# Placement of the two third-layer output products among the next trip's first-layer tiles on the tensor engine, in the feed-forward phases

A Trainium2 kernel in raw Bass, reviewed for correctness before it was run.

## The reference

~~~python
import numpy as np
import jax
import jax.numpy as jnp
def _softmax(x, axis=-1):
    return jax.nn.softmax(x, axis=axis)
def _gelu(x):
    return jax.nn.gelu(x, approximate=True)
def _silu(x):
    return jax.nn.silu(x)
def _sigmoid(x):
    return jax.nn.sigmoid(x)
def _layernorm(x, axis=-1, eps=1e-05):
    m = jnp.mean(x, axis=axis, keepdims=True)
    v = jnp.var(x, axis=axis, keepdims=True)
    return (x - m) / jnp.sqrt(v + eps)
def _scatter_add(tgt, idx, src, axis=0):
    return tgt.at[idx].add(src)
def _segment_sum(src, seg, n):
    return jax.ops.segment_sum(src, seg, n)
kernel_name = 'mk_macaron_d1_jaxref_r8_c2b3c5'
def setup_inputs(seed: int=0):
    np.random.seed(seed)
    _w = jnp.asarray
    def _L0_attn_setup():
        import jax, jax.numpy as jnp
        import numpy as np
        EMBED_DIM = 128
        NUM_HEADS = 16
        HEAD_DIM = EMBED_DIM // NUM_HEADS
        key = jax.random.key(seed)
        ks = jax.random.split(key, 9)
        B, S, E = (2, 256, EMBED_DIM)
        scale = 1.0 / np.sqrt(E)
        inp = {'x': jax.random.normal(ks[0], (B, S, E), dtype=jnp.float32), 'Wq': jax.random.normal(ks[1], (E, E), dtype=jnp.float32) * scale, 'bq': jnp.zeros((E,), dtype=jnp.float32), 'Wk': jax.random.normal(ks[2], (E, E), dtype=jnp.float32) * scale, 'bk': jnp.zeros((E,), dtype=jnp.float32), 'Wv': jax.random.normal(ks[3], (E, E), dtype=jnp.float32) * scale, 'bv': jnp.zeros((E,), dtype=jnp.float32), 'Wo': jax.random.normal(ks[4], (E, E), dtype=jnp.float32) * scale, 'bo': jnp.zeros((E,), dtype=jnp.float32)}
        return inp
    _L0_attn_in = _L0_attn_setup()
    def _L0_ffn_setup():
        import jax, jax.numpy as jnp
        import numpy as np
        D_IN, D_HID = (128, 512)
        def _ternary(key, shape):
            return jax.random.randint(key, shape, -1, 2).astype(jnp.float32)
        def _tlin(x, w, s):
            return jnp.einsum('bsi,oi->bso', x, w) * s
        key = jax.random.key(seed)
        ks = jax.random.split(key, 12)
        inv = lambda fan: 1.0 / np.sqrt(fan).astype(np.float32)
        return {'x': jax.random.normal(ks[0], (4, 256, D_IN), dtype=jnp.float32), 'w1_w': _ternary(ks[1], (D_HID, D_IN)), 'w1_s': jax.random.uniform(ks[2], (D_HID,), dtype=jnp.float32) * inv(D_IN), 'w2_w': _ternary(ks[3], (D_HID, D_IN)), 'w2_s': jax.random.uniform(ks[4], (D_HID,), dtype=jnp.float32) * inv(D_IN), 'h1_w': _ternary(ks[5], (D_HID, D_HID)), 'h1_s': jax.random.uniform(ks[6], (D_HID,), dtype=jnp.float32) * inv(D_HID), 'h2_w': _ternary(ks[7], (D_HID, D_HID)), 'h2_s': jax.random.uniform(ks[8], (D_HID,), dtype=jnp.float32) * inv(D_HID), 'w3_w': _ternary(ks[9], (D_IN, D_HID)), 'w3_s': jax.random.uniform(ks[10], (D_IN,), dtype=jnp.float32) * inv(D_HID)}
    _L0_ffn_in = _L0_ffn_setup()
    _d = {'L0_attn_x': _L0_attn_in['x'], 'L0_attn_Wq': _L0_attn_in['Wq'], 'L0_attn_bq': _L0_attn_in['bq'], 'L0_attn_Wk': _L0_attn_in['Wk'], 'L0_attn_bk': _L0_attn_in['bk'], 'L0_attn_Wv': _L0_attn_in['Wv'], 'L0_attn_bv': _L0_attn_in['bv'], 'L0_attn_Wo': _L0_attn_in['Wo'], 'L0_attn_bo': _L0_attn_in['bo'], 'L0_ffn_w1_w': _L0_ffn_in['w1_w'], 'L0_ffn_w1_s': _L0_ffn_in['w1_s'], 'L0_ffn_w2_w': _L0_ffn_in['w2_w'], 'L0_ffn_w2_s': _L0_ffn_in['w2_s'], 'L0_ffn_h1_w': _L0_ffn_in['h1_w'], 'L0_ffn_h1_s': _L0_ffn_in['h1_s'], 'L0_ffn_h2_w': _L0_ffn_in['h2_w'], 'L0_ffn_h2_s': _L0_ffn_in['h2_s'], 'L0_ffn_w3_w': _L0_ffn_in['w3_w'], 'L0_ffn_w3_s': _L0_ffn_in['w3_s']}
    _x0 = _d['L0_attn_x']
    _d['L0_attn_x'] = jax.random.normal(jax.random.fold_in(jax.random.key(seed), 1), (16, 256, 128), dtype=_x0.dtype)
    del _x0
    return _d
def reference(L0_attn_x, L0_attn_Wq, L0_attn_bq, L0_attn_Wk, L0_attn_bk, L0_attn_Wv, L0_attn_bv, L0_attn_Wo, L0_attn_bo, L0_ffn_w1_w, L0_ffn_w1_s, L0_ffn_w2_w, L0_ffn_w2_s, L0_ffn_h1_w, L0_ffn_h1_s, L0_ffn_h2_w, L0_ffn_h2_s, L0_ffn_w3_w, L0_ffn_w3_s):
    def _L0_attn_ref(x, Wq, bq, Wk, bk, Wv, bv, Wo, bo):
        import jax, jax.numpy as jnp
        import numpy as np
        EMBED_DIM = 128
        NUM_HEADS = 16
        HEAD_DIM = EMBED_DIM // NUM_HEADS
        B, S, E = x.shape
        H, D = (NUM_HEADS, HEAD_DIM)
        sm_scale = D ** (-0.5)
        def proj(W, b):
            y = jnp.einsum('bse,fe->bsf', x, W) + b
            return y.reshape(B, S, H, D).transpose(0, 2, 1, 3)
        q = proj(Wq, bq)
        k = proj(Wk, bk)
        v = proj(Wv, bv)
        scores = jnp.einsum('bhqd,bhkd->bhqk', q, k) * sm_scale
        attn = jax.nn.softmax(scores, axis=-1)
        o = jnp.einsum('bhqk,bhkd->bhqd', attn, v)
        o = o.transpose(0, 2, 1, 3).reshape(B, S, E)
        return jnp.einsum('bse,fe->bsf', o, Wo) + bo
    def _L0_ffn_ref(x, w1_w, w1_s, w2_w, w2_s, h1_w, h1_s, h2_w, h2_s, w3_w, w3_s):
        import jax, jax.numpy as jnp
        import numpy as np
        D_IN, D_HID = (128, 512)
        def _ternary(key, shape):
            return jax.random.randint(key, shape, -1, 2).astype(jnp.float32)
        def _tlin(x, w, s):
            return jnp.einsum('bsi,oi->bso', x, w) * s
        h = jax.nn.silu(_tlin(x, w1_w, w1_s)) * _tlin(x, w2_w, w2_s)
        h = jax.nn.gelu(_tlin(h, h1_w, h1_s), approximate=False)
        h = jax.nn.gelu(_tlin(h, h2_w, h2_s), approximate=False)
        return _tlin(h, w3_w, w3_s)
    x = L0_attn_x
    x = x + 0.5 * _L0_ffn_ref(_layernorm(x, axis=-1), L0_ffn_w1_w, L0_ffn_w1_s, L0_ffn_w2_w, L0_ffn_w2_s, L0_ffn_h1_w, L0_ffn_h1_s, L0_ffn_h2_w, L0_ffn_h2_s, L0_ffn_w3_w, L0_ffn_w3_s)
    x = x + _L0_attn_ref(_layernorm(x, axis=-1), L0_attn_Wq, L0_attn_bq, L0_attn_Wk, L0_attn_bk, L0_attn_Wv, L0_attn_bv, L0_attn_Wo, L0_attn_bo)
    x = x + 0.5 * _L0_ffn_ref(_layernorm(x, axis=-1), L0_ffn_w1_w, L0_ffn_w1_s, L0_ffn_w2_w, L0_ffn_w2_s, L0_ffn_h1_w, L0_ffn_h1_s, L0_ffn_h2_w, L0_ffn_h2_s, L0_ffn_w3_w, L0_ffn_w3_s)
    return x
_drawn_inputs = setup_inputs
def setup_inputs(seed=0):
    import zlib
    import numpy as np
    out = dict(_drawn_inputs(seed))
    spreads = {'L0_attn_bq': (0.0, 0.1),
     'L0_attn_bk': (0.0, 0.1),
     'L0_attn_bv': (0.0, 0.1),
     'L0_attn_bo': (0.0, 0.1)}
    factors = {}
    for name, (base, spread) in spreads.items():
        noise = np.random.default_rng([zlib.crc32(name.encode()), seed]).standard_normal(out[name].shape)
        drawn = base * np.exp(spread * noise) if base else spread * noise
        out[name] = jnp.asarray(drawn.astype(out[name].dtype))
    for name, factor in factors.items():
        out[name] = (out[name] * factor).astype(out[name].dtype)
    return out
~~~

## The kernel before

This version passed the check below.

Parts that the change does not touch are left out, as marked.

~~~python
from contextlib import ExitStack
import concourse.bass as bass
from concourse import mybir
F32 = mybir.dt.float32
F32R = mybir.dt.float32r
I32 = mybir.dt.int32
ALU = mybir.AluOpType
ACT = mybir.ActivationFunctionType
AX = mybir.AxisListType
P = 128
BANKS = 8
TOK = 512
TT = TOK // P
HT = 4
SLOTS = 4
EPS = 1e-5
RSQRT_MAGIC = 0x5F3759DF
NEWTON = 3
HEADS, HD = 16, 8
PAIRS = HEADS // 2
SEQ = 256
SCALE = HD ** -0.5
VW = HD + 1
VROW = 168
UNITS = 16
GROUPS = 4
SKEW = 8
GATE_BANKS = (0, 1, 4, 0, 1, 4, 0, 1)
UP_BANKS = (2, 3, 5, 2, 3, 5, 2, 3)
A_BANKS = (0, 1, 5) * 4 + (0, 1, 5, 1)
CREDIT = 2
W_CHUNKS = 11
C_W1, C_W2, C_H1, C_H2, C_W3 = 0, 1, 2, 6, 10
W_GROUPS = ((0, 1), (1, 2), (2, 3), (3, 5), (5, 7), (7, 9), (9, 11))
W_RAW = 3
def macaron_kernel(nc, x, w_ffn, w_att, s12, sg, s3, bqk, bv, bo, eye, out):
    NT = x.shape[0] // P
    NB = NT // TT
    NP = NB // 2
    NBATCH = x.shape[0] // SEQ
    NPAIR = NBATCH // 2
    x_t = x.rearrange("(t p) d -> p t d", p=P)
    out_t = out.rearrange("(t p) d -> p t d", p=P)
    qk_scratch = nc.dram_tensor("qk_scratch", (2, 2, 2, 2, 2, HD, PAIRS, SEQ), F32).ap()
    ctx = ExitStack()
    with ctx:
        def sb(name, shape, dt=F32, c=ctx):
            return c.enter_context(nc.sbuf_tensor(name, shape, dt))
        def sem(name):
            return ctx.enter_context(nc.semaphore(name))
        bank = [ctx.enter_context(nc.psum_tensor(f"bank{i}", [P, 512], F32)) for i in range(BANKS)]
        X = sb("X", [P, NT, P])
        WH = sb("WH", [P, W_CHUNKS, 512], F32R)
        WL = sb("WL", [P, W_CHUNKS, 512], F32R)
        WA = sb("WA", [P, 4, P])
        S12 = sb("S12", [P, 2, HT])
        SG = sb("SG", [P, 2, HT])
        S3 = sb("S3", [P, 1])
        S3H = sb("S3H", [P, 1])
        BQK = sb("BQK", [P, 2])
        BV = sb("BV", [P, TT, P])
        BO = sb("BO", [P, P])
        EYE = sb("EYE", [P, P])
        ONES = sb("ONES", [P, 2 * SEQ])
# ... lines 65 to 96 left out
        QA, KA = [None] * 2, [None] * 2
        qk = sb("qk", [P, 4, 2 * SEQ], F32R, att)
        V = [sb(f"V{i}", [P, TT, VROW], F32, att) for i in range(2)]
# ... lines 100 to 182 left out
        N_CONSTS = 3
        N_ATT_CONSTS = 3 + TT
        L2_LAST = HT * 2
        NORMS1 = NP + NPAIR - 1
        XN1 = NB + NPAIR
        L1_TILES = HT * 2
        HID_TILES = HT * 4
        block = ctx.enter_context(nc.Block())
# ... lines 191 to 319 left out
        def _(pool):
# ... lines 321 to 344 left out
            K = 4 * NEWTON - 1
# ... lines 346 to 382 left out
        def _(act):
            A = nc.scalar
# ... lines 385 to 392 left out
            def product_hi(n0, t):
                act.wait_ge(h_full, n0 + t + 1)
                A.activation(act_hi[0][:, t // HT, t % HT, :], silu[:, t % SLOTS, :], ACT.Copy).then_inc(h_hi, 1)
            def layer1(n0, between={}):
                for t in range(L1_TILES):
                    act.wait_ge(gate_mm, n0 + t + 1)
                    wait(act, h_lo, n0 + t - SLOTS + 1)
# ... lines 400 to 405 left out
            def hidden(n0, layer, j, between={}):
                for t in range(HT):
# ... lines 408 to 414 left out
                    if t in between:
                        between[t]()
            def output(n, j):
                act.wait_ge(out_mm, n + 1)
                A.activation(yT[:, j, :], bank[6 + j][:, :], ACT.Copy, scale=S3H[:, 0:1]).then_inc(y_scaled, 1)
# ... lines 420 to 430 left out
            def ffn_phase(f):
                t1, t2, nb = f * NB * HT, f * NP * HID_TILES, f * NB
                def body(i, first=False, more=True):
                    g = t2 + HID_TILES * i
                    into_att = f == 0 and not more
                    before = nb + 2 * i - 2
                    side = {0: lambda: product_hi(t1 + L1_TILES * i, L1_TILES - 1)}
                    if not first:
                        side |= {1: lambda: output(before, 0), 2: lambda: output(before + 1, 1)}
                    hidden(g, 0, 0, side)
                    hidden(g + HT, 0, 1)
                    hidden(g + 2 * HT, 1, 0, {1: lambda: x_to_sbuf(0)} if into_att else {})
                    if into_att:
                        high_q(0)
# ... lines 445 to 449 left out
                    if more:
                        layer1(t1 + L1_TILES * (i + 1))
                    else:
                        output(nb + 2 * i, 0)
                        output(nb + 2 * i + 1, 1)
                if f == 0:
                    weight_hi(0)
# ... lines 457 to 461 left out
                    act.wait_ge(consts_in, 16 * N_CONSTS)
                    layer1(t1, {t: lambda k=t + 4: weight_hi(k) for t in range(3)})
                    act.wait_ge(s3_half, 1)
                else:
                    layer1(t1, {3: lambda: o_to_sbuf(NBATCH - 1)})
                body(0, first=True)
                with act.Fori(1, NP - 1) as i:
# ... lines 469 to 526 left out
        def _(dve):
            D = nc.vector
# ... lines 529 to 541 left out
            def all_lo_max():
                G = len(W_GROUPS)
# ... lines 544 to 586 left out
            def product_lo(n0, t):
                dve.wait_ge(h_hi, n0 + t + 1)
                D.tensor_tensor(act_lo[0][:, t // HT, t % HT, :], silu[:, t % SLOTS, :],
                                act_hi[0][:, t // HT, t % HT, :].bitcast(F32), op=ALU.subtract)\
                    .then_inc(h_lo, 1)
            def layer1(n0, between={}):
                for t in range(L1_TILES):
                    dve.wait_ge(silu_done, n0 + t + 1)
                    dve.wait_ge(up_mm, n0 + t + 1)
# ... lines 596 to 664 left out
            def ffn_phase(f):
                t1, t2, nb, n0 = f * NB * HT, f * NP * HID_TILES, f * NB, f * NORMS1
                def body(i, first=False, more=True):
# ... lines 668 to 677 left out
                    def first_step():
                        product_lo(t1 + L1_TILES * i, L1_TILES - 1)
                        for step in steps[1:2]:
                            step()
# ... lines 682 to 701 left out
                    if more:
                        layer1(t1 + L1_TILES * (i + 1))
                    else:
                        residual(nb + 2 * i, 8 * i, 0)
# ... lines 706 to 709 left out
                if f == 0:
# ... lines 711 to 722 left out
                    D.tensor_scalar(S3H[:, :], S3[:, :], 0.5, None, ALU.mult).then_inc(s3_half, 1)
                    side = {t: lambda k=t + 2: weight_lo_max(k) for t in range(5)}
                    layer1(t1, side | {5: all_lo_max, 6: take_flag})
                    dve.wait_ge(x_rest_in, 16 * (NP - 1))
                    dve.wait_ge(att_in, 16 * N_ATT_CONSTS)
                else:
                    b = NBATCH - 1
                    layer1(t1, {0: lambda: norm_o(b), 1: lambda: scale_o(b), 5: lambda: add_att(b, 2 * b)})
                    dve.wait_ge(bias_added, NBATCH)
                body(0, first=True)
# ... lines 733 to 740 left out
                    if u == 2:
                        if prev2:
                            add_att(b - 2, 2 * b - 4)
                        low_max(b)
                    if u == 3 and norm is not None:
                        n, tile0, width = norm
                        normalise(n, tile0, 0)
                        if width > 4:
                            normalise(n, tile0 + 4, 4)
                    if u == 5 and v_pair is not None:
                        set_v(*v_pair)
                    if u == 8 and ahead is not None:
                        low_qk(ahead, 0)
                    if u == 9 and ahead is not None:
                        low_qk(ahead, 2)
                    if u >= 7:
                        for step in steps[u - 7:u - 6]:
                            step()
                    if u == SKEW + 4 and prev:
                        norm_o(b - 1)
                    if u == SKEW + 5 and prev:
                        scale_o(b - 1)
            for u in range(5, UNITS):
                max_unit(0, 0, u)
                if u == 12:
                    low_qk(1, 0)
            low_qk(1, 2)
            def att_body(i, par, ahead=True, more=True, first=False):
                if ahead:
                    q = i + 2
                    steps, norm = norm_steps(norm_of(q), 4 * q, 4), (norm_of(q), 4 * q, 4)
                elif not more:
                    steps, norm = norm_steps(NORMS1, 0, biased=4), (NORMS1, 0, 8)
                else:
                    steps, norm = (), None
                attend(2 * i, 0, prev=not first, prev2=not first, steps=steps)
                attend(2 * i + 1, 1, prev2=not first, more=more, norm=norm, ahead=i + 2 if ahead else None,
                       v_pair=(i + 1, 1 - par) if more else None)
            att_body(0, 0, first=True)
            att_body(1, 1)
            with dve.Fori(1, NPAIR // 2 - 1) as n:
                att_body(2 * n, 0)
                att_body(2 * n + 1, 1)
            att_body(NPAIR - 2, 0, ahead=False)
            att_body(NPAIR - 1, 1, ahead=False, more=False)
            add_att(NBATCH - 2, 2 * NBATCH - 4)
            low_x(NB, 0)
            low_x(NB + 1, 1)
            ffn_phase(1)
        @block.tensor
        def _(pe):
            T = nc.tensor
            T.sem_inc(pv_mm, CREDIT)
            MM = T.matmul
            def split_mm(dst, w, xs, general):
                todo = [(wh, part) for (wh, _), (xh, xl) in zip(w, xs) for part in (xh, xl)]
                if general:
                    todo += [(wl, part) for (_, wl), (xh, xl) in zip(w, xs) for part in (xh, xl)]
                for k, (a, b) in enumerate(todo):
                    ins = MM(dst, a, b, start=k == 0, stop=k == len(todo) - 1)
                return ins
            def w_of(c, t):
                return WH[:, c, P * t:P * t + P], WL[:, c, P * t:P * t + P]
            def layer1(n0, nblk, general, between={}):
                for t in range(L1_TILES):
                    j, n = t // HT, n0 + t
                    if t % HT == 0:
                        pe.wait_ge(xlo_done, nblk + j + 1)
                    xs = [(x_hi[:, j, :], x_lo[:, j, :])]
                    last = n - 3 if t >= 3 else n - 2
                    if t != 2:
                        wait(pe, silu_done, last + 1)
                    split_mm(bank[GATE_BANKS[t]][:, :], [w_of(C_W1, t % HT)], xs, general).then_inc(gate_mm, 1)
                    if t != 2:
                        wait(pe, h_full, last + 1)
                    split_mm(bank[UP_BANKS[t]][:, :], [w_of(C_W2, t % HT)], xs, general).then_inc(up_mm, 1)
                    if t in between:
                        between[t]()
            def inputs_of(layer, j):
                return [(act_hi[layer][:, j, k, :], act_lo[layer][:, j, k, :]) for k in range(HT)]
            def hidden(n0, layer, j, ready_sem, ready, general, between={}):
                pe.wait_ge(ready_sem, ready)
                xs = inputs_of(layer, j)
                c0 = (C_H1, C_H2)[layer]
                for t in range(HT):
                    pe.wait_ge(g_hi, n0 + t + 1)
                    split_mm(bank[4 + t % 2][:, :], [w_of(c0 + k, t) for k in range(HT)], xs, general)\
                        .then_inc(hid_mm, 1)
                    if t in between:
                        between[t]()
            def output(nblk, j, g_ready, general):
                pe.wait_ge(g_lo, g_ready + SLOTS)
                split_mm(bank[6 + j][:, :], [w_of(C_W3, k) for k in range(HT)], inputs_of(2, j), general)\
                    .then_inc(out_mm, 1)
            def transpose_x(nx, j):
                pe.wait_ge(xn_done, nx + 1)
                for t in range(TT):
                    ins = T.transpose(bank[6 + j][:, P * t:P * t + P], xn[:, 4 * j + t, :], EYE[:, :])
                ins.then_inc(xT_done, 1)
            def transpose_y(nblk, j):
                pe.wait_ge(y_scaled, nblk + 1)
                for t in range(TT):
                    ins = T.transpose(bank[6 + j][:, P * t:P * t + P], yT[:, j, P * t:P * t + P], EYE[:, :])
                ins.then_inc(y_back, 1)
            def transpose_att(q, t0):
                pe.wait_ge(xn_done, NB + q + 1)
                for t in range(TT):
                    ins = T.transpose(bank[6][:, P * t:P * t + P], xn[:, t0 + t, :], EYE[:, :])
                ins.then_inc(a_xT, 1)
            def project_q(q):
                pe.wait_ge(a_xT_sb, q + 1)
                MM(bank[7][:, :], WA[:, 0, :], xT[:, :], start=True, stop=True).then_inc(q_mm, 1)
            def project_k(q):
                pe.wait_ge(a_xT_sb, q + 1)
                MM(bank[6][:, :], WA[:, 1, :], xT[:, :], start=True, stop=True).then_inc(k_mm, 1)
            def project_v(q):
                for t in range(TT):
                    ins = MM(bank[7][:, P * t:P * t + P], xT[:, P * t:P * t + P], WA[:, 2, :],
                             start=True, stop=True)
                ins.then_inc(v_mm, 1)
            def max_scores(b, par, bb, u):
                qt, j, s = a_unit(u)
                ahead = next(d for d in range(1, UNITS) if A_BANKS[u - d] == A_BANKS[u])
                wait(pe, max_done, UNITS * b + u - ahead + 1)
                for i in range(2):
                    ins = MM(bank[A_BANKS[u]][:, SEQ * i:SEQ * i + SEQ],
                             QA[par][:, bb, 2 * j + i, P * qt:P * qt + P],
                             KA[par][:, s, bb, 2 * j + i, :], start=True, stop=True)
                ins.then_inc(a_mm, 1)
            def scores(b, par, bb, v):
                j, kt, s = b_unit(v)
                pe.wait_ge(exp_done, UNITS * b + v - 1 + CREDIT)
                for i in range(2):
                    ins = MM(bank[2 + v % 2][:, SEQ * i:SEQ * i + SEQ],
                             KA[par][:, s, bb, 2 * j + i, P * kt:P * kt + P],
                             QA[par][:, bb, 2 * j + i, :], start=True, stop=True)
                ins.then_inc(b_mm, 1)
            def weigh(b, par, bb, g, kt):
                pe.wait_ge(exp_done, UNITS * b + 4 * g + 2 * kt + 2 + CREDIT)
                if kt == 0 and g % 2 == 0:
                    wait(pe, o_out, 2 * b + g // 2)
                for h in range(4):
                    col = VW * (4 * g + h)
                    ins = MM(bank[4][32 * h:32 * h + 32, SEQ * (g % 2):SEQ * (g % 2) + SEQ],
                             V[par][:, 2 * bb + kt, col:col + 32],
                             probs[:, (4 * g + 2 * kt + h % 2) % 8, SEQ * (h // 2):SEQ * (h // 2) + SEQ],
                             start=kt == 0, stop=kt == 1, tile_position=(0, 32 * h))
                if kt == 1:
                    ins.then_inc(pv_mm, 1)
            def max_rows(b, bb):
                pe.wait_ge(max_done, UNITS * b + UNITS)
                for qt in range(2):
                    ins = T.transpose(bank[6][0:HEADS, P * qt:P * qt + P], neg_max[:, bb, qt, :], EYE[:, :])
                ins.then_inc(m_T, 1)
            def tokens_of_o(b):
                pe.wait_ge(o_out, 2 * b + 2)
                for qt in range(2):
                    for g in range(4):
                        ins = T.transpose(bank[6 + qt][:, P * g:P * g + P], oT[:, g, P * qt:P * qt + P],
                                          EYE[:, :])
                    ins.then_inc(o_tok, 1)
            def transpose_o(b):
                pe.wait_ge(o_norm, 2 * b + 2)
                for qt in range(2):
                    ins = T.transpose(bank[6][:, P * qt:P * qt + P], o_nat[:, qt, :], EYE[:, :])
                ins.then_inc(on_T, 1)
            def project_out(b):
                pe.wait_ge(on_T_sb, b + 1)
                for qt in range(2):
                    dst = bank[7][:, P * qt:P * qt + P]
                    ins = MM(dst, onT[:, P * qt:P * qt + P], WA[:, 3, :], start=True, stop=True)
                ins.then_inc(y_mm, 1)
            def ffn_bodies(f, general):
                t1, t2, nb, nx = f * NB * HT, f * NP * HID_TILES, f * NB, f * XN1
                def body(i, first=False, more=True):
                    g = t2 + HID_TILES * i
                    hl = t1 + L1_TILES * i
                    into_att = f == 0 and not more
                    pe.wait_ge(h_full, hl + 6)
                    hidden(g, 0, 0, h_lo, hl + HT, general)
                    before = nb + 2 * i - 2
                    hidden(g + HT, 0, 1, h_lo, hl + 2 * HT, general,
                           {} if first else {0: lambda: transpose_y(before, 0),
                                             1: lambda: transpose_y(before + 1, 1)})
                    def tokens():
                        pe.wait_ge(x_added, nb + 2 * i + CREDIT)
                        transpose_att(0, 0)
                    hidden(g + 2 * HT, 1, 0, g_lo, g + HT + SLOTS, general, {1: tokens} if into_att else {})
                    if more:
                        for j in range(2):
                            pe.wait_ge(x_added, nb + 2 * i - 1 + j + CREDIT)
                            transpose_x(nx + 2 * i + 2 + j, j)
                    if into_att:
                        project_q(0)
                        project_k(0)
                    hidden(g + 3 * HT, 1, 1, g_lo, g + 2 * HT + SLOTS, general)
                    if more:
                        def output_b():
                            pe.wait_ge(xlo_done, nb + 2 * i + 4)
                            output(nb + 2 * i + 1, 1, g + 4 * HT, general)
                        def outputs():
                            output(nb + 2 * i, 0, g + 3 * HT, general)
                            output_b()
                        layer1(hl + L1_TILES, nb + 2 * i + 2, general, {1: outputs})
                    else:
                        if into_att:
                            pe.wait_ge(q_lo, 1)
                            project_v(0)
                            pe.wait_ge(k_lo, 1)
                        else:
                            pe.wait_ge(x_added, nb + 2 * i + CREDIT)
                        output(nb + 2 * i, 0, g + 3 * HT, general)
                        if into_att:
                            pe.wait_ge(v_set, 4 + 1)
                        output(nb + 2 * i + 1, 1, g + 4 * HT, general)
                    if into_att:
                        pe.wait_ge(pads_in[0][0], 64)
                        pe.wait_ge(qk_loaded[0][0], 96)
                        pe.wait_ge(g_hi, NP * HID_TILES + CREDIT)
                        for u in range(3):
                            max_scores(0, 0, 0, u)
                    if not more:
                        transpose_y(nb + 2 * i, 0)
                        if into_att:
                            for u in range(3, 5):
                                max_scores(0, 0, 0, u)
                        transpose_y(nb + 2 * i + 1, 1)
                if f == 1:
                    b = NBATCH - 1
                    def tokens():
                        pe.wait_ge(xlo_done, NB + 2)
                        tokens_of_o(b)
                    layer1(t1, nb, general, {1: tokens, 3: lambda: transpose_o(b), 4: lambda: project_out(b)})
                    pe.wait_ge(att_added, NBATCH)
                body(0, first=True)
                with pe.Fori(1, NP - 1) as i:
                    body(i)
                body(NP - 1, more=False)
            def ffn_phase(f, low_weights):
                if f == 0:
                    pe.wait_ge(eye_in, 16)
                    transpose_x(0, 0)
                    transpose_x(1, 1)
                    pe.wait_ge(w_lo, 2)
                    def sum_low_max():
                        pe.wait_ge(ones_set, 1)
                        pe.wait_ge(lo_reduced, len(W_GROUPS) + 1)
                        MM(bank[6][0:1, 0:1], ONES[:, 0:1], lo_max[:, len(W_GROUPS):len(W_GROUPS) + 1],
                           start=True, stop=True).then_inc(flag_sum, 1)
                    layer1(0, 0, True)
                    sum_low_max()
                    pe.wait_ge(flag_set, 1)
                    pe.reg_load(low_weights, flag[0:1, 0:1].bitcast(I32))
                with pe.If_ne(low_weights, 0):
                    ffn_bodies(f, True)
                with pe.Else():
                    ffn_bodies(f, False)
            low_weights = T.alloc_register("low_weights")
            ffn_phase(0, low_weights)
            def attend(b, pair, par, bb, prev=True, prev2=True, own=True, more=True, steps=UNITS,
                       ahead=None, v_pair=None):
                npar, nbb = (par, 1) if bb == 0 else (1 - par, 0)
                ppar, pbb = (par, 0) if bb == 1 else (1 - par, 1)
                if more:
                    of = pair + 1 - nbb
                    pe.wait_ge(pads_in[npar][nbb], 64)
                    pe.wait_ge(qk_loaded[npar][nbb], 48 * (of - npar) + 96)
                    if nbb == 0 and not (isinstance(pair, int) and pair == 0):
                        pe.wait_ge(qa_cleared, 32 * pair)
                for u in range(steps):
                    if more:
                        max_scores(b + 1, npar, nbb, u)
                    for d, v in in_step(u, prev, own):
                        at = (b - d, par, bb) if d == 0 else (b - d, ppar, pbb)
                        if d == 0 and v == 0:
                            pe.wait_ge(m_loaded, 64 * (b + 1))
                        if v < UNITS:
                            scores(*at, v)
                        if v >= 4 and v % 4 == 0:
                            weigh(*at, v // 4 - 1, 0)
                        if v >= 6 and v % 4 == 2:
                            weigh(*at, v // 4 - 1, 1)
                    if u == 1 and prev2:
                        project_out(b - 2)
                    if u == 1 and own:
                        if not prev2:
                            pe.wait_ge(m_lo, b) if prev else pe.wait_ge(k_lo, 2)
                        max_rows(b, bb)
                    if u == 3 and not own:
                        pe.wait_ge(att_added, b - 1)
                        transpose_x(XN1, 0)
                        transpose_x(XN1 + 1, 1)
                    if u == 4 and v_pair is not None:
                        pe.wait_ge(att_added, b - 1) if prev2 else pe.wait_ge(q_lo, 2)
                        project_v(v_pair)
                    if u == 5 and ahead is not None:
                        pe.wait_ge(m_lo, b + 1)
                        transpose_att(ahead, 0)
                    if u == 7 and ahead is not None:
                        pe.wait_ge(v_set, 4 + v_pair + 1)
                        project_q(ahead)
                    if u == 8 and ahead is not None:
                        project_k(ahead)
                    if u == SKEW + 3 and own and prev:
                        if ahead is not None:
                            pe.wait_ge(k_lo, ahead + 1)
                        else:
                            pe.wait_ge(m_lo, b + 1)
                            if v_pair is not None:
                                pe.wait_ge(v_set, 4 + v_pair + 1)
                        tokens_of_o(b - 1)
                    if u == 15 and own and prev:
                        transpose_o(b - 1)
            for u in range(5, UNITS):
                max_scores(0, 0, 0, u)
                if u == 6:
                    pe.wait_ge(x_added, NB + CREDIT)
                    transpose_att(1, 4)
                if u == 10:
                    project_q(1)
                if u == 13:
                    project_k(1)
            def att_body(i, par, ahead=True, more=True, first=False):
                attend(2 * i, i, par, 0, prev=not first, prev2=not first)
                attend(2 * i + 1, i, par, 1, prev2=not first, more=more, ahead=i + 2 if ahead else None,
                       v_pair=i + 1 if more else None)
            att_body(0, 0, first=True)
            att_body(1, 1)
            with pe.Fori(1, NPAIR // 2 - 1) as n:
                att_body(2 * n, 0)
                att_body(2 * n + 1, 1)
            att_body(NPAIR - 2, 0, ahead=False)
            att_body(NPAIR - 1, 1, ahead=False, more=False)
            attend(NBATCH, NPAIR, 0, 0, own=False, more=False, steps=SKEW + 3)
            ffn_phase(1, low_weights)
def kernel(**inputs):
    import numpy as np
    import concourse.bacc as bacc
    from concourse.bass_utils import run_bass_kernel_spmd
    g = {k.removeprefix("L0_"): np.asarray(v) for k, v in inputs.items()}
    x = g["attn_x"]
    def columns(v):
        return v.reshape(-1, P).T
    def k_major(w):
        return w.T.reshape(-1, P, w.shape[0]).transpose(1, 0, 2)
    def by_pair(v):
        return np.moveaxis(v.reshape(*v.shape[:-1], PAIRS, 2, HD), -3, -1).reshape(v.shape)
    ffn = [k_major(g[n]).reshape(P, -1, 512) for n in ("ffn_w1_w", "ffn_w2_w", "ffn_h1_w", "ffn_h2_w", "ffn_w3_w")]
    arrays = {
        "x": x.reshape(-1, P),
        "w_ffn": np.concatenate(ffn, axis=1),
        "w_att": np.stack([by_pair(g["attn_" + n].T) for n in ("Wq", "Wk")]
                          + [g["attn_" + n].T for n in ("Wv", "Wo")], axis=1),
        "s12": np.stack([columns(g["ffn_w1_s"]), columns(g["ffn_w2_s"])], axis=1),
        "sg": np.stack([columns(g["ffn_h1_s"]), columns(g["ffn_h2_s"])], axis=1),
        "s3": columns(g["ffn_w3_s"]),
        "bqk": np.stack([by_pair(g["attn_bq"]), by_pair(g["attn_bk"])], axis=1),
        "bv": g["attn_bv"],
        "bo": g["attn_bo"],
        "eye": np.eye(P, dtype=np.float32),
    }
    arrays = {k: np.ascontiguousarray(v) for k, v in arrays.items()}
    nc = bacc.Bacc("TRN2", target_bir_lowering=False, num_devices=1)
    args = {k: nc.dram_tensor(k, v.shape, F32, kind="ExternalInput").ap() for k, v in arrays.items()}
    out = nc.dram_tensor("out", arrays["x"].shape, F32, kind="ExternalOutput").ap()
    macaron_kernel(nc, out=out, **args)
    r = run_bass_kernel_spmd(nc, [arrays], core_ids=[0])
    return r.results[0]["out"].reshape(x.shape)
~~~

## The change

The tensor engine previously issued both output products of a trip together, after tile 1 of the next trip's first layer. It had to stop there until the very last hidden activations had been split into high and low parts. The change spreads the two products out: block 0's output follows tile 2 and block 1's follows tile 5. First-layer matmuls then fill the time in which the scalar and vector engines finish the last hidden tiles.

~~~diff
--- before.py
+++ after.py
@@ -937,12 +937,10 @@
                     if more:
                         def output_b():
                             pe.wait_ge(xlo_done, nb + 2 * i + 4)
                             output(nb + 2 * i + 1, 1, g + 4 * HT, general)
-                        def outputs():
-                            output(nb + 2 * i, 0, g + 3 * HT, general)
-                            output_b()
-                        layer1(hl + L1_TILES, nb + 2 * i + 2, general, {1: outputs})
+                        layer1(hl + L1_TILES, nb + 2 * i + 2, general,
+                               {2: lambda: output(nb + 2 * i, 0, g + 3 * HT, general), 5: output_b})
                     else:
                         if into_att:
                             pe.wait_ge(q_lo, 1)
                             project_v(0)
~~~

## The check

The check is the build for the chip, then a run in the instruction-level simulator with its race detector on. The run must end, and the outputs must be finite and agree with the reference within bounds. The ways it can end:

A. it passes
B. a data race: two accesses to the same memory (SBUF, PSUM or DRAM) that nothing orders, a PSUM bank conflict among them
C. a semaphore race: a wait that different increments can meet, or an increment or clear that is not ordered with a wait and can change what the wait sees
D. deadlock or hang: instructions wait on each other for ever, whether the build finds the cycle, the simulator stops, or the run times out
E. NaN or inf turns up in an output or on the way
F. wrong values: finite, but they differ from the reference by more than the check allows
G. a read of memory that was never written or still holds another tile's data, or an access out of bounds
H. the build refuses the kernel: no space, an operand or instruction that the hardware rules do not allow, or a check of the builder such as low-precision accumulation
I. the chip stops the program with an error

## The review, before the run

The change touches only the PE stream, in bodies with `more=True`: `body(0)` and the `Fori(1, NP - 1)` trips of both phases. With 4096 rows, NB = 8 and NP = 4.

**Banks 4 and 5, hidden layer to next layer 1 (highest risk).** `hidden` writes `bank[4 + t % 2]`. `GATE_BANKS[2]` is 4 and `UP_BANKS[2]` is 5, so layer-1 tile 2 takes over both banks. At that tile PE waits for nothing, because `if t != 2:` skips both the `silu_done` and the `h_full` wait.

Take phase 0, i = 0, so g = 0 and hl = 0.
- The last `hidden(g + 3 * HT, 1, 1, ...)` produces tiles 12 to 15, with tile 14 in bank 4 and tile 15 in bank 5.
- Its guard is `pe.wait_ge(g_hi, n0 + t + 1)`. Before tile 15 that is `g_hi >= 16`. With the credit of 2 (compare `NP * HID_TILES + CREDIT`), only tiles 0 to 13 are proven consumed.
- Layer-1 tile 0 (n = 8) waits `xlo_done >= 3`, `silu_done >= 7` and `h_full >= 7`.
- Tile 1 (n = 9) waits `silu_done >= 8` and `h_full >= 8`. These silu and h counts belong to the previous layer 1 and say nothing about hidden tiles 14 and 15.
- Tile 2 then writes gate into bank 4 and up into bank 5.

In the old code `outputs` ran after tile 1. Its `output_b` waited `g_lo >= g + 4 * HT + SLOTS` = 20, which with the credit of 4 means all 16 hidden tiles were split. That wait also proved that ACT had finished reading banks 4 and 5.

Now block 0's output comes after tile 2's matmuls, and its wait of 16 covers only tiles 0 to 11. The wait of 20 comes after tile 5. So nothing shown orders ACT's read of tile 15 in bank 5, and probably tile 14 in bank 4, before tile 2's writes.

**A possible transitive order.** Tile 0 waits `xlo_done >= nb + 2i + 3`, which DVE posts. It would cover bank 5 if DVE issued block 0's `low_x` after consuming hidden tile 15. That code is left out. The transposes feeding `low_x` are issued before the last `hidden`, and the old placement used layer-1 tiles 0 and 1 as filler while the last tiles finished. Both point to an earlier `low_x`. If it sits before tile 15's low part, bank 5 is likely still exposed. `xlo_done >= nb + 2i + 4` is not waited for until tile 4. This place deserves the least trust.

The Trainium skill's PSUM page says that a TensorE write and a ScalarE read of the same bank and quadrant at the same time collide, and that the hardware does not arbitrate. In the simulator the race detector should report the pair first. Overwritten hidden sums would be the consequence.

**Banks 6 and 7.** Output 0 overwrites the transposed x in bank 6, and tile 0's `xlo_done` wait covers its readers. Output 1 in bank 7 keeps its own `xlo_done` wait, and tile 4 already makes the same wait. Safe.

**Other layer-1 bank reuse.** Tile 5 (banks 4 and 5) waits for tile 2 through `last = n - 3`. Tiles 3, 4, 6 and 7 do likewise. The next body's `h_full >= hl + 6` hands banks 4 and 5 back to `hidden`. Safe.

**Activations read by the outputs.** `inputs_of(2, j)` is rewritten only by the next trip's second hidden layer. ACT reaches that after `output(before, 0)` and `output(before + 1, 1)`, which wait on `out_mm`. Safe.

**Counts and deadlock.** `out_mm` still rises twice per trip and in the same order. Both increments come before the next `hidden`, where ACT waits for them. ACT's and DVE's layer 1 need `gate_mm`, `up_mm` and `h_lo`; for tiles 3 to 7 PE must first pass output 0, and for tiles 6 and 7 output 1 too, but their `g_lo` waits (16 and 20) are met by hidden tiles that precede layer 1 on ACT and DVE. No cycle appears.

**Closures, shapes, numerics.** The lambda's `i` is a `body` argument and `g` is computed inside `body`, and it runs inside the same call. No operand, dtype or start/stop flag changes. Accumulation groups are not interleaved, since `between` runs after both groups of a tile.

Chances: A 9%, B 84%, C 1%, D 2%, E 1%, F 2%, G 0.5%, H 0.3%, I 0.2%.

Forecast: B

## The result

The version failed with a data race.

~~~text
PsumBankConflict: PSUM bank conflict (core 0): Activation READ(bank4) and the earlier PE WRITE(bank4) both use PSUM bank 4, partitions 0-31, and nothing orders them: the earlier instruction is PE instruction #219 and engine Activation is only synchronized with PE instructions through #201. Two engines may not access one 2048-byte PSUM bank within the same 32-partition quadrant at the same time, reads included and whether or not their bytes overlap (here partitions 0-127 on PE and 0-127 on Activation): the bank is one single-ported RAM per partition and the hardware does not arbitrate. On trn2 the NEFF runs to completion and NRT reports TRAINIUM_NC_ERROR_TYPE_PSUM_COLLISION (NRT_EXEC_COMPLETED_WITH_ERR, code 1004), a colliding read can return corrupted data and a colliding Activation or DVE write is mostly dropped; measured for every pairing of a PE write, an Activation read or write and a DVE read or write in one block, clean across quadrants and across banks. Order the two with a semaphore wait, or put them on different banks. (neuron-cc's scheduler fences such pairs, in a pass concourse does not run; Tile serializes the accesses to each PSUM bank.)
Prior Instruction I-6123 :  PE Matmult out=[dt.float32@bank4_set:[[512, 128], [1, 512]]] in=[dt.float32r@x_lo_set:[[1024, 128], [1, 512]], dt.float32r@WH_set+256:[[5632, 128], [1, 128]]] start_tensor_calc=False stop_tensor_calc=True tile_size=(128, 128) tile_position=(0, 0)  update:S[gate_mm]++1
Current Instruction I-857 : ACT Activation wait:S[g_lo]>=15 out=[dt.float32@full_set+1024:[[2048, 128], [1, 512]]] in=[dt.float32@bank4_set:[[512, 128], [1, 512]], 0, dt.float32@SG_set+6:[[8, 128], [1, 1]], 0] func=ActivationFunctionType.Gelu 
~~~

## The repair

A later version passed the same check. Against the failing version:

~~~diff
--- before.py
+++ after.py
@@ -929,23 +929,29 @@
                     if more:
                         for j in range(2):
                             pe.wait_ge(x_added, nb + 2 * i - 1 + j + CREDIT)
                             transpose_x(nx + 2 * i + 2 + j, j)
                     if into_att:
                         project_q(0)
                         project_k(0)
                     hidden(g + 3 * HT, 1, 1, g_lo, g + 2 * HT + SLOTS, general)
                     if more:
+                        def free_banks():
+                            pe.wait_ge(g_hi, g + 4 * HT + CREDIT)
+                        def output_a():
+                            output(nb + 2 * i, 0, g + 3 * HT, general)
                         def output_b():
                             pe.wait_ge(xlo_done, nb + 2 * i + 4)
                             output(nb + 2 * i + 1, 1, g + 4 * HT, general)
+                        side = {2: [output_a], 5: [output_b]}
+                        side[1] = side.get(1, []) + [free_banks]
                         layer1(hl + L1_TILES, nb + 2 * i + 2, general,
-                               {2: lambda: output(nb + 2 * i, 0, g + 3 * HT, general), 5: output_b})
+                               {t: lambda steps=steps: [step() for step in steps] for t, steps in side.items()})
                     else:
                         if into_att:
                             pe.wait_ge(q_lo, 1)
                             project_v(0)
                             pe.wait_ge(k_lo, 1)
                         else:
                             pe.wait_ge(x_added, nb + 2 * i + CREDIT)
                         output(nb + 2 * i, 0, g + 3 * HT, general)
                         if into_att:
~~~

## Which parts matter

Each of these was run through the same check:

- only the part of the repair at lines 938 to 938 (from `def output_b():`) of the failing version: failed with a data race, as before

## Why

**Cause.** Layer-1 tile 2 takes bank 4 for its gate product and bank 5 for its up product (`GATE_BANKS`, `UP_BANKS`). The hidden layers also write these banks, through `bank[4 + t % 2]`. At that tile PE skips both waits because of `if t != 2:`, so the banks must already be free when tile 2 is reached.

Before the change, `outputs` ran after tile 1 and included `output_b`, which waited on `g_lo` for the last hidden tile. That wait also proved the hidden banks read. The change moved block 0's output to tile 2 and `output_b` to tile 5. `between[t]()` runs after a tile's matmuls, so nothing now stands between tile 1 and tile 2.

**The message, decoded.**
- The Activation waits for `g_lo>=15`. With the credit of `SLOTS` = 4 that is the slot wait of tile 14. `full_set+1024` is slot 2, and `SG_set+6` is layer 1, t = 2. It is therefore the Gelu of hidden tile 14, which sits in bank 4. The constant 15 gives g = 0: the first trip of the first feed-forward phase.
- The PE write reads `WH_set+256` (chunk `C_W1`, columns of tile 2) and `x_lo_set` at j = 0, and it raises `gate_mm`. It is the gate product of the next layer 1's tile 2. Its last matmul uses WH rather than WL, so this is the `general=False` branch.

**The counts.** Each hidden tile there is 8 matmuls, and each gate or up product is 2. Counting back from #219:
- tile 2's gate is #218–219;
- tiles 1 and 0 are #210–217;
- hidden tile 15 is #202–209;
- hidden tile 14 ends at #201, exactly where Activation's synchronization stops.

This fits if only matmuls are numbered.

**What PE had waited for.**
- Before hidden tile 15 it waited `g_hi >= 16`. With the credit of 2, that proves tiles 0 to 13 consumed, and not 14.
- Tile 0 adds `xlo_done >= 3`, `silu_done >= 7` and `h_full >= 7`.
- Tile 1 adds `silu_done >= 8` and `h_full >= 8`, both about the previous layer 1.

The tool found that none of these orders tile 14's read against the write. PE could put gate sums over hidden sums not yet read.

**Repair.** The effective lines are
`pe.wait_ge(g_hi, g + 4 * HT + CREDIT)` and `side[1] = side.get(1, []) + [free_banks]`.

After tile 1, PE now waits for `g_hi` 18 in the first trip. That is all 16 hidden tiles plus the credit, so both bank 4 and bank 5 are read before tile 2 writes. This is a real order and not a silenced check. Because g follows the trip, every trip with `more=True` gets it. The outputs stay after tiles 2 and 5, so the new placement is kept.

The part at line 938 alone inserts the definitions of `free_banks` and `output_a`. It failed as before, as expected, because nothing calls `free_banks`. `output_a` and the list-valued dictionary are plumbing. The lines that build `side` and pass it to `layer1` were not run without the definitions.

**Not settled.** The tool stopped at bank 4. The same hazard on bank 5, between hidden tile 15 and tile 2's up product, follows from the code but was not reported. The code that raises `g_hi` and places `low_x` is left out.

## On a chip

Yes, it can do harm, depending on timing. The Trainium skill's PSUM page and the tool message both say that a TensorE write and a ScalarE access to one bank and quadrant at once are not arbitrated, end in status 1004 and can return corrupted data. The code adds a second harm: if PE gets there first without overlapping, the Gelu of a hidden tile reads first-layer gate sums.

## The review in hindsight

The review was right in cause and letter. The deciding step was counting the credit in `pe.wait_ge(g_hi, n0 + t + 1)`: "With the credit of 2 ..., only tiles 0 to 13 are proven consumed". It then saw that `output_b`'s wait had been guarding banks 4 and 5 until it moved behind tile 5.

One point stayed hedged. It wrote "ACT's read of tile 15 in bank 5, and probably tile 14 in bank 4". The tool reported tile 14 in bank 4, which PE writes first because a tile's gate product precedes its up product. The "probably" rested on the left-out position of `low_x`, which the review named openly as unresolved. The run shows that `xlo_done` does not cover tile 14 either.

## What to carry to other kernels

Before moving a call that contains a wait, list every buffer that the wait protected, not only the operands of the moved call. Here a wait written for the activations' low parts had also been guarding the reuse of two PSUM banks. Where a writer skips its own bank wait, as with `if t != 2:`, find the line that stands in for it and subtract any initial credit before deciding which tiles it proves read. If the work must move, leave an explicit wait for the bank's last read at the old place, and check its count.
